# A change to a kernel

A Trainium2 kernel in Tile for eight cores. Each change is traced through the code before it is run; then its result is given, and at the end why.

## The inputs

From the reference program:

~~~python
kernel_name = 'mk_cond_seq_d1_seqx_r4_d685b3'
~~~

The reference program's inputs, by name, type and shape, before any split over the cores:

~~~text
x: bfloat16 [8, 256, 288]
cond_1152: bfloat16 [8, 288]
L0_cond_w_mod: bfloat16 [288, 1728]
L0_cond_b_mod: bfloat16 [1728]
L0_cond_w_qkv: bfloat16 [288, 864]
L0_cond_b_qkv: bfloat16 [864]
L0_cond_g_q: bfloat16 [18]
L0_cond_g_k: bfloat16 [18]
L0_cond_w_proj: bfloat16 [288, 288]
L0_cond_b_proj: bfloat16 [288]
L0_cond_w1: bfloat16 [288, 1152]
L0_cond_b1: bfloat16 [1152]
L0_cond_w2: bfloat16 [1152, 288]
L0_cond_b2: bfloat16 [288]
~~~

## The kernel

This version passes the check below.

~~~python
import math
from concourse import bass, mybir
from concourse.libnrt import PhysicalAddress, get_fabric, logical_to_physical_core_id
F32 = mybir.dt.float32
BF16 = mybir.dt.bfloat16
I32 = mybir.dt.int32
ALU = mybir.AluOpType
ACTF = mybir.ActivationFunctionType
AX = mybir.AxisListType
ET = mybir.EngineType
N_CORES = 8
H = 288
NH = 16
HD = 18
MLP = 1152
KC = 96
NM = MLP // 128
EPS = 1e-6
SAFE_BOUND = 64.0
WA = 2 * H + 32
def input_shard_spec():
    cores = ("core_a", "core_b", "hbm")
    return {"x": (cores, None, None), "cond_1152": (cores, None)}
def bc(ap, dim, n):
    ap = ap.unsqueeze(dim)
    shape = list(ap.shape)
    shape[dim] = n
    return ap.broadcast_to(shape)
def row(ap):
    return ap.rearrange("(o n) -> o n", o=1)
def kp(k):
    return KC + 1 if k == 2 else KC
def kernel(tc, ins, outs):
    nc = tc.nc
    with (
        tc.sbuf_pool(name="sb", bufs=1) as sb,
        tc.sbuf_pool(name="prob", bufs=3) as prob,
        tc.psum_pool(name="ps", bufs=1) as ps,
    ):
        body(tc, nc, ins, outs[0], sb, prob, ps)
def body(tc, nc, ins, out, sb, prob, ps):
    x = ins["x"]
    c = ins["cond_1152"]
    w_mod, b_mod = ins["L0_cond_w_mod"], ins["L0_cond_b_mod"]
    w_qkv, b_qkv = ins["L0_cond_w_qkv"], ins["L0_cond_b_qkv"]
    g_q, g_k = ins["L0_cond_g_q"], ins["L0_cond_g_k"]
    w_proj, b_proj = ins["L0_cond_w_proj"], ins["L0_cond_b_proj"]
    w1, b1 = ins["L0_cond_w1"], ins["L0_cond_b1"]
    w2, b2 = ins["L0_cond_w2"], ins["L0_cond_b2"]
    pe, dve, act, pool = nc.tensor, nc.vector, nc.scalar, nc.gpsimd
    def S(shape, dt, name):
        return sb.tile(shape, dt, name=name)
    def P(bank, name, shape, dt=F32):
        return ps.tile(list(shape), dt, name=name, offset=2048 * bank)
    tok = [slice(0, 128), slice(128, 256)]
    xs = S([128, 2, H], BF16, "xs")
    cT = S([KC, 3], BF16, "cT")
    gqk = S([1, 2, HD], BF16, "gqk")
    wm = S([KC + 1, 3, 6 * H], BF16, "wm")
    wq = S([KC + 1, 3, 3 * H], BF16, "wq")
    wp = S([73, 4, H], BF16, "wp")
    w1s = S([KC + 1, 3, MLP], BF16, "w1s")
    w2s = S([128, NM, H], BF16, "w2s")
    b2b = S([128, H], BF16, "b2b")
    w_mod_v = w_mod.rearrange("(k p) n -> p k n", p=KC)
    w_qkv_v = w_qkv.rearrange("(k p) n -> p k n", p=KC)
    nc.sync.dma_start(out=xs[:], in_=x.rearrange("o (t p) h -> p (o t) h", p=128))
    nc.sync.dma_start(out=wq[0:KC, :, 0 : 2 * H], in_=w_qkv_v[:, :, 0 : 2 * H])
    nc.sync.dma_start(out=wm[0:KC, :, 0:WA], in_=w_mod_v[:, :, 0:WA])
    nc.sync.dma_start(out=gqk[:, 0, :], in_=row(g_q))
    nc.sync.dma_start(out=gqk[:, 1, :], in_=row(g_k))
    nc.sync.dma_start(out=wq[0:KC, :, 2 * H :], in_=w_qkv_v[:, :, 2 * H :])
    nc.sync.dma_start(out=wm[0:KC, :, WA:], in_=w_mod_v[:, :, WA:])
    nc.sync.dma_start(out=wp[0:72], in_=w_proj.rearrange("(g m) n -> m g n", g=4))
    nc.sync.dma_start(out=w1s[0:KC], in_=w1.rearrange("(k p) n -> p k n", p=KC))
    nc.sync.dma_start(out=w2s[:], in_=w2.rearrange("(m p) n -> p m n", p=128))
    nc.sync.dma_start(out=wp[72:73, 3, :], in_=row(b_proj))
    nc.sync.dma_start(out=w1s[KC : KC + 1, 2, :], in_=row(b1))
    nc.sync.dma_start(out=b2b[:], in_=row(b2).broadcast_to([128, H]))
    eps = S([128, 1], F32, "eps")
    ident = S([128, 128], BF16, "ident")
    nhalf = S([128, NH], F32, "nhalf")
    mean128 = S([128, 128], BF16, "mean128")
    one1 = S([1, 1], F32, "one1")
    onec = S([KC, 1], F32, "onec")
    ebase = S([KC, 3], F32, "ebase")
    qk = S([128, 2, 2, 2, 8, 32], BF16, "qk")
    va = S([128, 2, NH, HD + 1], BF16, "va")
    xnT = [S([KC + 1, 3, 128], BF16, f"xnT{t}") for t in range(2)]
    xmT = [S([KC + 1, 3, 128], BF16, f"xmT{t}") for t in range(2)]
    oT = [S([128, 4, 128], BF16, f"oT{t}") for t in range(2)]
    sT = S([KC + 1, 3], BF16, "sT")
    sB = S([KC + 1, 3, 128], BF16, "sB")
    grow = S([1, 4, 32], F32, "grow")
    every = S([128, 2, N_CORES, H], BF16, "every")
    tiny = S([128, 1], F32, "tiny")
    with tc.manual_schedule(engines={ET.PE, ET.DVE, ET.Activation, ET.Pool}):
        with nc.allow_non_contiguous_dma(reason="288 elements"):
            act.dma_start(out=cT[:], in_=c.rearrange("o (k p) -> p (o k)", p=KC))
        dve.memset(mean128[:], 1.0 / 128.0)
        dve.memset(eps[:], EPS)
        dve.memset(one1[:], 1.0)
        act.activation(out=tiny[:], in_=eps[:], func=ACTF.Sqrt)
        act.dma_start(out=wq[KC : KC + 1, 2, :], in_=row(b_qkv))
        act.dma_start(out=wm[KC : KC + 1, 2, :], in_=row(b_mod))
        dve.memset(wq[KC : KC + 1, 0:2, 0 : 2 * H], 0.0)
        dve.memset(grow[:], 0.0)
        dve.memset(grow[:, :, 0:1], 1.0)
        pool.memset(ident[:], 1.0)
        pool.affine_select(
            out=ident[:], in_=ident[:], pattern=[[-1, 128]], compare_op=ALU.is_equal,
            fill=0.0, base=0, channel_multiplier=1,
        )
        pool.memset(ebase[:], math.e)
        pool.memset(sT[:], 1.0)
        pool.memset(nhalf[:], -0.5)
        pool.memset(onec[:], 1.0)
        for t in range(2):
            pool.memset(xnT[t][KC : KC + 1, 2, :], 1.0)
        dve.memset(qk[:].rearrange("p a b c d e -> p (a b c d e)"), 0.0)
        def keep_busy(n, dst, cols=512):
            for _ in range(n):
                pe.matmul(
                    dst[:, 0:cols], lhsT=mean128[:], rhs=bc(mean128[:], 1, 4)[:, 0 : cols // 128, :],
                    start=True, stop=True, skip_group_check=True,
                )
        busy = P(5, "busy", [128, 512])
        keep_busy(9, busy)
        st = S([128, 2, 6], F32, "st")
        mv = S([128, 2, 2], F32, "mv")
        sd = S([128, 2], F32, "sd")
        rs = S([128, 2], F32, "rs")
        nmr = S([128, 2], F32, "nmr")
        xc = [S([128, H], BF16, f"xc{t}") for t in range(2)]
        for t in range(2):
            dve.bn_stats(out=st[:, t, :], in_=xs[:, t, :])
        for t in range(2):
            dve.bn_aggr(out=mv[:, t, :], in_=st[:, t, :])
        act.activation(out=sd[:], in_=mv[:, :, 1], func=ACTF.Sqrt, bias=eps[:])
        nega = S([KC, 3], F32, "nega")
        ex = S([KC, 3], F32, "ex")
        sg = S([KC, 3], F32, "sg")
        pool.tensor_scalar(out=nega[:], in0=cT[:], scalar1=-1.0, scalar2=80.0, op0=ALU.mult, op1=ALU.min)
        pool.tensor_tensor(out=ex[:], in0=ebase[:], in1=nega[:], op=ALU.pow)
        dve.reciprocal(rs[:], sd[:])
        dve.tensor_scalar(out=ex[:], in0=ex[:], scalar1=1.0, scalar2=None, op0=ALU.add)
        dve.scalar_tensor_tensor(out=nmr[:], in0=mv[:, :, 0], scalar=-1.0, in1=rs[:], op0=ALU.mult, op1=ALU.mult)
        dve.reciprocal(sg[:], ex[:])
        act.activation(out=xc[1][:], in_=xs[:, 1, :], func=ACTF.Identity, bias=nmr[:, 1:2], scale=rs[:, 1:2])
        dve.tensor_scalar(
            out=xc[0][:], in0=xs[:, 0, :], scalar1=mv[:, 0, 0:1], scalar2=rs[:, 0:1], op0=ALU.subtract, op1=ALU.mult
        )
        dve.tensor_tensor(out=sT[0:KC], in0=sg[:], in1=cT[:], op=ALU.mult)
        xT_ps = [P(2 + t, f"xT{t}", [KC, 3, 128], BF16) for t in range(2)]
        def x_T(t):
            for k in range(3):
                pe.transpose(xT_ps[t][:, k, :], xc[t][:, k * KC : (k + 1) * KC], ident[:])
        x_T(0)
        wsum = S([KC + 1, 2, 3, 2, 8], F32, "wsum")
        wneg = S([KC + 1, 2, 3, 2, 8], BF16, "wneg")
        tree = S([KC + 1, 3, 8, 12], F32, "tree")
        def by_head(half, s):
            a = s * H + half * (H // 2)
            return wq[:, :, a : a + H // 2].rearrange("p k (g d) -> p k g d", d=HD)
        def means(half, s):
            dve.tensor_reduce(out=wsum[:, half, :, s], in_=by_head(half, s), axis=AX.X, op=ALU.add)
        def means_tree(half, s, wsum):
            w = by_head(half, s)
            pool.tensor_tensor(out=tree[:, :, :, 0:9], in0=w[:, :, :, 0:9], in1=w[:, :, :, 9:18], op=ALU.add)
            pool.tensor_tensor(out=tree[:, :, :, 9:12], in0=tree[:, :, :, 0:3], in1=tree[:, :, :, 3:6], op=ALU.add)
            pool.tensor_tensor(out=tree[:, :, :, 9:12], in0=tree[:, :, :, 9:12], in1=tree[:, :, :, 6:9], op=ALU.add)
            pool.tensor_tensor(out=tree[:, :, :, 9], in0=tree[:, :, :, 9], in1=tree[:, :, :, 10], op=ALU.add)
            pool.tensor_tensor(out=wsum[:, half, :, s], in0=tree[:, :, :, 9], in1=tree[:, :, :, 11], op=ALU.add)
        def means_scale(half, eng, wneg, wsum):
            eng.tensor_scalar(
                out=wneg[:, half].rearrange("p a b c -> p (a b c)"), in0=wsum[:, half].rearrange("p a b c -> p (a b c)"),
                scalar1=-1.0 / HD, scalar2=None, op0=ALU.mult,
            )
        means_tree(0, 0, wsum)
        means(0, 1)
        gg = S([1, HD], F32, "gg")
        gvec = S([128, 1], F32, "gvec")
        gmax = S([1, 1], F32, "gmax")
        unsafe = S([1, 1], I32, "unsafe")
        dve.scalar_tensor_tensor(
            out=gg[:], in0=gqk[:, 0, :], scalar=HD**-0.5, in1=gqk[:, 1, :], op0=ALU.mult, op1=ALU.mult
        )
        dve.tensor_reduce(out=gmax[:], in_=gg[:], axis=AX.X, op=ALU.max, apply_absolute_value=True)
        dve.tensor_copy(grow[:, :, 1 : HD + 1], bc(gg[:], 1, 4))
        dve.tensor_scalar(
            out=unsafe[:], in0=gmax[:], scalar1=float(HD), scalar2=SAFE_BOUND, op0=ALU.mult, op1=ALU.is_gt
        )
        modv = S([KC, 12], F32, "modv")
        def mod_into(mp, j0):
            for j in range(6):
                a = (j0 + j) * KC
                w = min(128, 6 * H - a)
                for k in range(3):
                    pe.matmul(
                        mp[0:w, j : j + 1], lhsT=wm[0 : kp(k), k, a : a + w], rhs=sT[0 : kp(k), k : k + 1],
                        start=(k == 0), stop=(k == 2),
                    )
        def mod_evac(mp, dst):
            dve.tensor_copy(modv[:, dst : dst + 3], mp[0:KC, 0:3])
            dve.tensor_scalar(
                out=modv[:, dst + 3 : dst + 6], in0=mp[0:KC, 3:6], scalar1=1.0, scalar2=None, op0=ALU.add
            )
        mp = P(4, "mod_ps", [128, 6])
        mod_into(mp, 0)
        x_T(1)
        gv_ps = P(5, "gv_ps", [128, 1])
        pe.matmul(gv_ps[:], lhsT=grow[:].rearrange("p a b -> p (a b)"), rhs=one1[:], start=True, stop=True)
        busy = P(1, "busy2", [128, 512])
        keep_busy(1, busy)
        means_tree(1, 0, wsum)
        flag = nc.values_load(
            unsafe[0:1, 0:1], engines=(ET.PE, ET.Activation, ET.Pool), min_val=0, max_val=1,
            skip_runtime_bounds_check_because="is_gt writes 0 or 1",
        )
        mod_evac(mp, 0)
        def modulate(dst, src_ps, o, k, on_act):
            sc, sh = modv[:, o + 3 + k : o + 4 + k], modv[:, o + k : o + k + 1]
            if on_act:
                act.activation(out=dst[0:KC, k, :], in_=src_ps[:, k, :], func=ACTF.Identity, bias=sh, scale=sc)
            else:
                dve.tensor_scalar(
                    out=dst[0:KC, k, :], in0=src_ps[:, k, :], scalar1=sc, scalar2=sh, op0=ALU.mult, op1=ALU.add
                )
        for k in range(3):
            modulate(xnT[0], xT_ps[0], 0, k, False)
            modulate(xnT[1], xT_ps[1], 0, k, True)
        HH = H // 2
        sq = S([128, 2, 2, 2 * HH], F32, "sq")
        ss = S([128, 2, 2, NH], F32, "ss")
        sdk = S([128, 2, 2, NH], F32, "sdk")
        rqk = S([128, 2, 2, NH], F32, "rqk")
        def heads(ap):
            return ap.rearrange("p (h d) -> p h d", d=HD)
        def project(half, t, pq, wneg=wneg):
            for k in range(3):
                pe.matmul(
                    pq[:, 0:H].rearrange("p (s e) -> p s e", s=2), lhsT=xnT[t][0 : kp(k), k, :],
                    rhs=wq[0 : kp(k), k, 0 : 2 * H].rearrange("p (s a e) -> p s a e", s=2, a=2)[:, :, half],
                    start=(k == 0), stop=False,
                )
            for k in range(3):
                pe.matmul(
                    heads(pq[:, 0:H]), lhsT=xnT[t][0 : kp(k), k, :],
                    rhs=bc(wneg[0 : kp(k), half, k].rearrange("p s h -> p (s h)"), 2, HD), start=False, stop=(k == 2),
                )
        def sumsq(half, t):
            dve.tensor_reduce(out=ss[:, half, t], in_=heads(sq[:, half, t]), axis=AX.X, op=ALU.add)
        def normed(half, t, pq):
            dve.tensor_tensor(
                out=qk[:, half, t].rearrange("p s h d -> p (s h) d")[:, :, 1 : HD + 1],
                in0=heads(pq[:, 0:H]), in1=bc(rqk[:, half, t], 2, HD), op=ALU.mult,
            )
        kT = S([128, 4, 256], BF16, "kT")
        qT = S([128, 4, 256], BF16, "qT")
        def flip(half, t, bank, name):
            f = P(bank, name, [128, 2, 2, 128], BF16)
            for s in (1, 0):
                for g in range(2):
                    pe.transpose(
                        f[:, s, g, :], qk[:, half, t, s, 4 * g : 4 * g + 4, :].rearrange("p h d -> p (h d)"), ident[:]
                    )
            return f
        def evac_k(half, t, f):
            dve.tensor_scalar(
                out=kT[:, 2 * half : 2 * half + 2, tok[t]], in0=f[:, 1], scalar1=gvec[:], scalar2=None, op0=ALU.mult
            )
        def evac_q(half, t, f):
            dve.tensor_copy(qT[:, 2 * half : 2 * half + 2, tok[t]], f[:, 0])
        def fold(lo, hi, tmp, largest):
            if not largest:
                pool.tensor_tensor(out=lo, in0=lo, in1=hi, op=ALU.add)
                return
            pool.tensor_tensor(out=tmp, in0=hi, in1=lo, op=ALU.subtract)
            pool.tensor_scalar(out=tmp, in0=tmp, scalar1=0.0, scalar2=None, op0=ALU.max)
            pool.tensor_tensor(out=lo, in0=lo, in1=tmp, op=ALU.add)
        def halve(buf, n, largest, tmp=None):
            while n > 1:
                h = n // 2
                fold(buf[:, :, 0:h], buf[:, :, h : 2 * h], tmp[:, :, 0:h] if largest else None, largest)
                if n % 2:
                    fold(buf[:, :, 0:1], buf[:, :, 2 * h : n], tmp[:, :, 0:1] if largest else None, largest)
                n = h
        def fallback():
            fsq = S([128, NH, HD], F32, "fsq")
            fq = S([128, NH, HD], F32, "fq")
            fwsum = S([KC + 1, 2, 3, 2, 8], F32, "fwsum")
            fwneg = S([KC + 1, 2, 3, 2, 8], BF16, "fwneg")
            fsd = S([128, NH], F32, "fsd")
            frs = S([128, NH], F32, "frs")
            fs = S([128, 8, 256], F32, "fs")
            ft = S([128, 8, 128], F32, "ft")
            fg = S([128, 1], F32, "fg")
            act.activation(out=fg[:], in_=gv_ps[:], func=ACTF.Copy)
            for half in range(2):
                for s in range(2):
                    means_tree(half, s, fwsum)
                means_scale(half, pool, fwneg, fwsum)
                for t in range(2):
                    pq = P(6, f"f_{half}{t}", [128, 512])
                    project(half, t, pq, fwneg)
                    act.activation(out=fq[:], in_=heads(pq[:, 0:H]), func=ACTF.Copy)
                    pool.tensor_tensor(out=fsq[:], in0=fq[:], in1=fq[:], op=ALU.mult)
                    halve(fsq[:], HD, False)
                    pool.tensor_scalar(
                        out=fsd[:], in0=fsq[:, :, 0], scalar1=1.0 / HD, scalar2=EPS,
                        op0=ALU.mult, op1=ALU.add,
                    )
                    pool.tensor_tensor(out=frs[:], in0=fsd[:], in1=nhalf[:], op=ALU.pow)
                    pool.tensor_tensor(
                        out=qk[:, half, t].rearrange("p s h d -> p (s h) d")[:, :, 1 : HD + 1],
                        in0=fq[:], in1=bc(frs[:], 2, HD), op=ALU.mult,
                    )
                    f = flip(half, t, 7, f"f_f{half}{t}")
                    act.activation(out=kT[:, 2 * half : 2 * half + 2, tok[t]], in_=f[:, 1], func=ACTF.Copy, scale=fg[:])
                    act.activation(out=qT[:, 2 * half : 2 * half + 2, tok[t]], in_=f[:, 0], func=ACTF.Copy)
                for t in range(2):
                    for h in range(8):
                        g, j = 2 * half + h // 4, h % 4
                        fp = P(6 + h % 2, f"f_s{half}{t}{h}", [128, 512])
                        pe.matmul(
                            fp[:, 0:256], lhsT=qT[32 * j : 32 * j + 32, g, tok[t]],
                            rhs=kT[32 * j : 32 * j + 32, g, :], start=True, stop=True,
                        )
                        act.activation(out=fs[:, h, :], in_=fp[:, 0:256], func=ACTF.Copy)
                    halve(fs[:], 256, True, ft[:])
                    pool.tensor_scalar(
                        out=qk[:, half, t, 0, :, 0:1], in0=fs[:, :, 0:1], scalar1=-1.0, scalar2=None, op0=ALU.mult
                    )
        with tc.If(flag > 0, preferred_fallthrough_block=False):
            fallback()
        means_scale(0, dve, wneg, wsum)
        means(1, 1)
        means_scale(1, dve, wneg, wsum)
        dve.tensor_copy(gvec[:], gv_ps[:])
        pool.tensor_copy(sB[:], bc(sT[:], 2, 128))
        pool.memset(va[:, :, :, HD : HD + 1], 1.0)
        for t in range(2):
            pool.memset(oT[t][:], 1.0)
            pool.memset(xmT[t][KC : KC + 1, 2, :], 1.0)
        pq = {}
        def square(half, t):
            act.activation(out=sq[:, half, t], in_=pq[half, t][:, 0:H], func=ACTF.Square)
        def project_v(t, vp):
            for k in range(3):
                pe.matmul(
                    vp[:], lhsT=xnT[t][0 : kp(k), k, :], rhs=wq[0 : kp(k), k, 2 * H : 3 * H],
                    start=(k == 0), stop=(k == 2),
                )
        for half in range(2):
            for t in range(2):
                pq[half, t] = P(6 * half + t, f"pq{half}{t}", [128, 512])
                project(half, t, pq[half, t])
        vm = [P(4 + t, f"vm_ps{t}", [128, 512]) for t in range(2)]
        vp = [v[:, 0:H] for v in vm]
        mp2 = vm[0][:, 384:390]
        mod_into(mp2, 9)
        project_v(0, vp[0])
        project_v(1, vp[1])
        def root(half):
            act.activation(out=sdk[:, half], in_=ss[:, half], func=ACTF.Sqrt, bias=eps[:], scale=1.0 / HD)
        square(0, 0)
        sumsq(0, 0)
        square(0, 1)
        sumsq(0, 1)
        square(1, 0)
        root(0)
        sumsq(1, 0)
        square(1, 1)
        dve.reciprocal(rqk[:, 0], sdk[:, 0])
        act.activation(out=modv[:, 6:9], in_=mp2[0:KC, 0:3], func=ACTF.Copy)
        act.activation(out=modv[:, 9:12], in_=mp2[0:KC, 3:6], func=ACTF.Identity, bias=onec[:])
        sumsq(1, 1)
        root(1)
        act.activation(out=tiny[:], in_=eps[:], func=ACTF.Exp)
        normed(0, 0, pq[0, 0])
        normed(0, 1, pq[0, 1])
        flA = [flip(0, 0, 0, "fA0")]
        flA.append(flip(0, 1, 1, "fA1"))
        dve.reciprocal(rqk[:, 1], sdk[:, 1])
        evac_k(0, 0, flA[0])
        evac_q(0, 0, flA[0])
        evac_k(0, 1, flA[1])
        busy = P(2, "busy1", [128, 512])
        keep_busy(2, busy)
        act.activation(out=va[:, 0, :, 0:HD], in_=heads(vp[0][:]), func=ACTF.Copy)
        act.activation(out=va[:, 1, :, 0:HD], in_=heads(vp[1][:]), func=ACTF.Copy)
        for t in range(2):
            normed(1, t, pq[1, t])
        steps = [(t, g) for t in range(2) for g in range(4)]
        s_all = P(2, "s_all", [128, 4, 2, 2, 128])
        sp, pt, op, ob_ps = {}, {}, {}, {}
        def spare(n, tile, lo, cols=192):
            for _ in range(n):
                pe.matmul(
                    tile[:, lo : lo + cols], lhsT=mean128[:], rhs=bc(mean128[:, 0:64], 1, 3)[:, 0 : cols // 64, :],
                    start=True, stop=True, skip_group_check=True,
                )
        def scores(n):
            t, g = steps[n]
            for kt in range(2):
                for j in range(4):
                    pe.matmul(
                        s_all[:, j, n % 2, kt, :], lhsT=kT[32 * j : 32 * j + 32, g, tok[kt]],
                        rhs=qT[32 * j : 32 * j + 32, g, tok[t]], start=True, stop=True, skip_group_check=True,
                    )
        def expo(n):
            pt[n] = prob.tile([128, 4, 2, 128], BF16, name="pt")
            act.activation(out=pt[n][:], in_=s_all[:, :, n % 2], func=ACTF.Exp)
        def attend_tile(t, lo, hi, bank):
            ob_ps[bank] = P(bank, f"o_ps{t}{lo}", [128, 512])
            for i in range(lo, hi):
                a = 4 * (i - lo) * (HD + 1)
                op[t, i] = ob_ps[bank][:, a : a + 4 * (HD + 1)].rearrange("p (a e) -> p a e", e=HD + 1)
            op[t, lo, hi] = ob_ps[bank][:, 0 : 4 * (hi - lo) * (HD + 1)].rearrange("p (a e) -> p a e", e=HD + 1)
        def attend(n):
            t, g = steps[n]
            for j in range(4):
                for kt in range(2):
                    pe.matmul(
                        op[t, g][:, j, :], lhsT=pt[n][:, j, kt, :], rhs=va[:, kt, 4 * g + j, :],
                        start=(kt == 0), stop=(kt == 1),
                    )
        rec = [S([128, NH], F32, f"rec{t}") for t in range(2)]
        on = [S([128, NH, HD], BF16, f"on{t}") for t in range(2)]
        def normalise(t, lo, hi):
            r = slice(4 * lo, 4 * hi)
            o = op[t, lo, hi]
            dve.reciprocal(rec[t][:, r], o[:, :, HD])
            dve.tensor_tensor(out=on[t][:, r], in0=o[:, :, 0:HD], in1=bc(rec[t][:, r], 2, HD), op=ALU.mult)
        def out_T(t, lo, hi, bank):
            f = P(bank, f"oT_ps{t}{lo}", [72, hi - lo, 128], BF16)
            for i in range(lo, hi):
                pe.transpose(f[:, i - lo, :], on[t][:, 4 * i : 4 * i + 4].rearrange("p h d -> p (h d)"), ident[:])
            return f
        def out_evac(t, lo, hi, f):
            dve.tensor_copy(oT[t][0:72, lo:hi], f[:])
        x1 = {}
        def residual(t):
            x1[t] = P(6 + t, f"x1_{t}", [128, 512])
            pe.matmul(x1[t][:, 0:H], lhsT=ident[:], rhs=xs[:, t, :], start=True, stop=False, skip_group_check=True)
        def proj(t, lo, hi):
            for k in range(lo, hi):
                n = 73 if k == 3 else 72
                pe.matmul(
                    x1[t][:, 0:H], lhsT=oT[t][0:n, k, :], rhs=wp[0:n, k, :],
                    start=False, stop=(k == 3), skip_group_check=True,
                )
        st2 = [S([128, 6], F32, f"st2{t}") for t in range(2)]
        mv2 = [S([128, 2], F32, f"mv2{t}") for t in range(2)]
        rs2 = [S([128, 1], F32, f"rs2{t}") for t in range(2)]
        xc2 = [S([128, H], BF16, f"xc2{t}") for t in range(2)]
        dg = [S([128, 128], BF16, f"dg{t}") for t in range(2)]
        def norm2_stats(t):
            dve.bn_stats(out=st2[t][:], in_=x1[t][:, 0:H])
            dve.bn_aggr(out=mv2[t][:], in_=st2[t][:])
            dve.tensor_scalar(out=rs2[t][:], in0=mv2[t][:, 1:2], scalar1=EPS, scalar2=None, op0=ALU.add)
            pool.tensor_tensor(out=rs2[t][:], in0=rs2[t][:], in1=nhalf[:, 0:1], op=ALU.pow)
        def norm2_xc(t):
            dve.tensor_scalar(
                out=xc2[t][:], in0=x1[t][:, 0:H], scalar1=mv2[t][:, 0:1], scalar2=None, op0=ALU.subtract
            )
        def norm2_diag(t):
            dve.tensor_scalar(out=dg[t][:], in0=ident[:], scalar1=rs2[t][:], scalar2=None, op0=ALU.mult)
        def mlp_T(t, banks, on_act):
            f = [P(b, f"xT2_{t}{i}", [KC, 3, 128]) for i, b in enumerate(banks)]
            order = (2, 0, 1) if on_act else (0, 1, 2)
            for k in order:
                pe.matmul(
                    f[k // 2 if on_act else 0][:, k, :], lhsT=xc2[t][:, k * KC : (k + 1) * KC], rhs=dg[t][:],
                    start=True, stop=True,
                )
            return f
        def mlp_mod(t, f, on_act):
            order = (2, 0, 1) if on_act else (0, 1, 2)
            for k in order:
                dst, src = xmT[t][0:KC, k, :], f[k // 2 if on_act else 0][:, k, :]
                sc, sh = modv[:, 9 + k : 10 + k], modv[:, 6 + k : 7 + k]
                if on_act and k == 2:
                    act.activation(out=dst, in_=src, func=ACTF.Identity, bias=sh, scale=sc)
                else:
                    dve.tensor_scalar(out=dst, in0=src, scalar1=sc, scalar2=sh, op0=ALU.mult, op1=ALU.add)
        hT = [S([128, NM, 128], BF16, f"hT{t}") for t in range(2)]
        hp = {}
        def up(t, i, bank):
            hp[t, i] = P(bank, f"h_ps{t}{i}", [128, 3, 128])
            for m in range(3):
                for k in range(3):
                    pe.matmul(
                        hp[t, i][:, m, :], lhsT=w1s[0 : kp(k), k, (3 * i + m) * 128 : (3 * i + m + 1) * 128],
                        rhs=xmT[t][0 : kp(k), k, :], start=(k == 0), stop=(k == 2),
                    )
        def gelu(t, i):
            act.activation(out=hT[t][:, 3 * i : 3 * i + 3, :], in_=hp[t, i][:], func=ACTF.Gelu_apprx_tanh)
        ob = [S([128, H], BF16, f"ob{t}") for t in range(2)]
        def down_bias(t):
            pe.matmul(x1[t][:, 0:H], lhsT=mean128[:], rhs=b2b[:], start=False, stop=False, skip_group_check=True)
        def down(t, i):
            for m in range(3 * i, 3 * i + 3):
                pe.matmul(
                    x1[t][:, 0:H], lhsT=hT[t][:, m, :], rhs=w2s[:, m, :],
                    start=False, stop=(m == NM - 1), skip_group_check=True,
                )
        gate = S([128, 2, H], BF16, "gate")
        def gates(i, j0, bank):
            gp = P(bank, f"gate_ps{i}", [128, H])
            for k in range(3):
                pe.matmul(
                    gp[:], lhsT=sB[0 : kp(k), k, :], rhs=wm[0 : kp(k), k, j0 * H : (j0 + 1) * H],
                    start=(k == 0), stop=(k == 2),
                )
            return gp
        def warm(n, bank):
            spare(n, ob_ps[bank], 304)
        def gate_w2(eng, lo, hi):
            for m in range(lo, hi):
                eng.tensor_tensor(out=w2s[:, m, :], in0=w2s[:, m, :], in1=gate[:, 1, :], op=ALU.mult)
        scores(0)
        expo(0)
        fl = [flip(1, 0, 6, "fB0")]
        scores(1)
        expo(1)
        attend_tile(0, 0, 3, 0)
        fl.append(flip(1, 1, 7, "fB1"))
        evac_k(1, 0, fl[0])
        evac_q(1, 0, fl[0])
        evac_k(1, 1, fl[1])
        gp0 = gates(0, 2, 6)
        evac_q(1, 1, fl[1])
        evac_q(0, 1, flA[1])
        scores(2)
        expo(2)
        scores(3)
        expo(3)
        attend(0)
        gp1 = gates(1, 5, 7)
        dve.tensor_copy(gate[:, 0, :], gp0[:])
        dve.tensor_copy(gate[:, 1, :], gp1[:])
        dve.tensor_tensor(out=wp[0:72, 0:3], in0=wp[0:72, 0:3], in1=bc(gate[0:72, 0, :], 1, 3), op=ALU.mult)
        gate_w2(pool, 0, 5)
        scores(4)
        expo(4)
        attend(1)
        attend(2)
        normalise(0, 0, 3)
        attend_tile(1, 0, 2, 1)
        attend_tile(0, 3, 4, 7)
        scores(5)
        expo(5)
        attend(3)
        residual(0)
        warm(1, 1)
        f0 = out_T(0, 0, 3, 0)
        dve.tensor_tensor(out=wp[0:73, 3], in0=wp[0:73, 3], in1=gate[0:73, 0, :], op=ALU.mult)
        normalise(0, 3, 4)
        out_evac(0, 0, 3, f0)
        scores(6)
        expo(6)
        attend(4)
        f0 = out_T(0, 3, 4, 0)
        out_evac(0, 3, 4, f0)
        proj(0, 0, 4)
        scores(7)
        expo(7)
        attend(5)
        norm2_stats(0)
        attend_tile(1, 2, 4, 0)
        warm(2, 1)
        attend(6)
        residual(1)
        norm2_xc(0)
        normalise(1, 0, 2)
        warm(3, 0)
        act.activation(out=tiny[:], in_=eps[:], func=ACTF.Gelu_apprx_tanh)
        attend(7)
        fill = P(5, "fill", [128, 512])
        keep_busy(2, fill)
        norm2_diag(0)
        xf = mlp_T(0, (2, 3), True)
        normalise(1, 2, 4)
        f1 = out_T(1, 0, 4, 1)
        mlp_mod(0, xf, True)
        act.activation(out=oT[1][0:72, :], in_=f1[:], func=ACTF.Copy)
        gate_w2(pool, 5, 6)
        up(0, 0, 4)
        gelu(0, 0)
        proj(1, 0, 4)
        norm2_stats(1)
        gate_w2(dve, 6, NM)
        norm2_xc(1)
        pool.tensor_tensor(out=b2b[:], in0=b2b[:], in1=gate[:, 1, :], op=ALU.mult)
        norm2_diag(1)
        up(0, 1, 5)
        gelu(0, 1)
        up(0, 2, 2)
        gelu(0, 2)
        down(0, 0)
        down(0, 1)
        xf = mlp_T(1, (0, 3), True)
        mlp_mod(1, xf, True)
        down_bias(1)
        down(0, 2)
        up(1, 0, 4)
        gelu(1, 0)
        dve.tensor_tensor(out=ob[0][:], in0=x1[0][:, 0:H], in1=b2b[:], op=ALU.add)
        up(1, 1, 5)
        gelu(1, 1)
        up(1, 2, 2)
        gelu(1, 2)
        for i in range(3):
            down(1, i)
        act.activation(out=ob[1][:], in_=x1[1][:, 0:H], func=ACTF.Copy)
    out_v = out.rearrange("r (t p) h -> p t r h", p=128)
    with tc.collective(replica_groups=[list(range(N_CORES))], shared_outs=[every[:]], sems=2) as cc:
        for arm in tc.SwitchCoreId([ET.Pool, ET.SP]):
            rank = arm.logical % 8
            def peer(r):
                phys = logical_to_physical_core_id(arm.logical - rank + r, arm.node_id_4)
                return PhysicalAddress.from_phys(phys, node_id=arm.node_id_4)
            def mask(a, b):
                return get_fabric().get_dma_mask(a.rid, int(a.se_id), b.rid, int(b.se_id))
            if rank == 0:
                n_eng = sum(bin(mask(peer(r), arm.pa)).count("1") for r in range(1, N_CORES))
                cc.wait_entry_barrier(synchronizes=[every[:]])
                for t in range(2):
                    nc.sync.dma_start(out=out_v[:, t, 0, :], in_=ob[t][:])
                    cc.wait_inc(cc.sems[t], n_eng, acquire=[every[:, t, 1:, :]])
                    nc.sync.dma_start(out=out_v[:, t, 1:, :], in_=every[:, t, 1:, :])
            else:
                dst = peer(0)
                for t in range(2):
                    cc.remote_dma(
                        every[:, t, rank, :], ob[t][:], remote_sem=cc.sems[t],
                        pid=dst.pnc, routing_id=dst.rid, dma_engine_mask=mask(arm.pa, dst),
                    )
~~~

## The check

Each version is built for the chip and then run in the instruction-level simulator with its race detector on. The run must end, and the outputs must be finite and agree with the reference within bounds. A version can fail by a data race, a semaphore race, a deadlock, NaN or inf, wrong values, a read of memory that it has not written, or a refusal by the build. The simulator fills memory that was never written with NaN and refuses most reads of bytes that still belong to an earlier tile. Tile gives a tile its slot at its first write; tiles of one tag take their slots in the order in which the code first writes them, while other ready work may be reordered; a deadlock over slots is found when the kernel is built.

## Change 1, to the kernel above

~~~diff
--- before.py
+++ after.py
@@ -392,7 +392,6 @@
         for t in range(2):
             normed(1, t, pq[1, t])
         steps = [(t, g) for t in range(2) for g in range(4)]
-        s_all = P(2, "s_all", [128, 4, 2, 2, 128])
         sp, pt, op, ob_ps = {}, {}, {}, {}
         def spare(n, tile, lo, cols=192):
             for _ in range(n):
@@ -402,15 +401,16 @@
                 )
         def scores(n):
             t, g = steps[n]
+            sp[n] = P(2 + 2 * (n % 2), f"s_ps{n}", [128, 4, 2, 128])
             for kt in range(2):
                 for j in range(4):
                     pe.matmul(
-                        s_all[:, j, n % 2, kt, :], lhsT=kT[32 * j : 32 * j + 32, g, tok[kt]],
+                        sp[n][:, j, kt, :], lhsT=kT[32 * j : 32 * j + 32, g, tok[kt]],
                         rhs=qT[32 * j : 32 * j + 32, g, tok[t]], start=True, stop=True, skip_group_check=True,
                     )
         def expo(n):
             pt[n] = prob.tile([128, 4, 2, 128], BF16, name="pt")
-            act.activation(out=pt[n][:], in_=s_all[:, :, n % 2], func=ACTF.Exp)
+            act.activation(out=pt[n][:], in_=sp[n][:], func=ACTF.Exp)
         def attend_tile(t, lo, hi, bank):
             ob_ps[bank] = P(bank, f"o_ps{t}{lo}", [128, 512])
             for i in range(lo, hi):
~~~

### Trace

1. The diff, hunk by hunk.
 - Hunk 1 removes `s_all = P(2, "s_all", [128, 4, 2, 2, 128])`, one float32 PSUM tile from bank 2.
 - Hunk 2, in `scores`, adds `sp[n] = P(2 + 2 * (n % 2), f"s_ps{n}", [128, 4, 2, 128])` and moves the matmul output to `sp[n][:, j, kt, :]`.
 - Hunk 2, in `expo`, moves the read to `sp[n][:]`. Eight new tiles, `s_ps0` to `s_ps7`, take the place of one.

2. Sizes. The old tile held 4·2·2·128·4 = 8192 bytes per partition, banks 2 to 5. Its j stride was 2·2·128·4 = 2048 bytes, so head j lay alone in bank 2+j, with the two parities and two kt in that bank. The new tile holds 4·2·128·4 = 4096 bytes. Even n takes banks 2 and 3, odd n takes banks 4 and 5. The total footprint is the same, and nothing reaches banks 6, 7, 0 or 1.

3. Does any single matmul output cross a bank? Output (j, kt) starts at 1024·j + 512·kt and is 512 bytes long. The starts are 0, 512, 1024, 1536, 2048 and so on, so none crosses 2048.

4. Who owned these banks before? `sp[0]` follows `xT_ps` (last read by `modulate`) and `busy1` in bank 2. `sp[1]` follows `vm` in banks 4 and 5, read by the two `va` copies and by the `modv[:, 6:9]` and `modv[:, 9:12]` copies. All those readers are issued before `scores(0)`, so each release can be met without any later score.

5. Can the slots deadlock? On PE the order is scores 0, flip, scores 1, flip, `gates`, scores 2. `scores(2)` needs banks 2 and 3 back, which is `expo(0)` on ScalarE. `expo(0)` needs only `scores(0)` and a `prob` slot. For n = 3, `expo(3)` needs the slot of `pt[0]`, freed by `attend(0)`; that follows `scores(3)` on PE and does not need `expo(3)`. At the end, `scores(7)` waits for `expo(5)`, issued earlier. `mlp_T(0, (2, 3), True)` waits for `expo(6)`, and `fill` in bank 5 waits for `expo(7)`. No cycle appears.

6. Is every byte that `expo` reads written? The loops cover kt 0 and 1 and j 0 to 3: eight blocks of 128 columns, all 1024 float32 of the tile. The output `pt[n]` has the same shape, [128, 4, 2, 128]. `sp` exists as a dict before `scores` runs. Names and values are complete.

7. Does `start=True` harm a neighbour block? It clears the has_written bits of the bank, not the data, and no score block accumulates. The values stay.

8. Which row tiles write one bank? The operands are `kT[32 * j : 32 * j + 32, g, tok[kt]]` and `qT[32 * j : 32 * j + 32, g, tok[t]]`, with K = 32. Each j is therefore its own row group: rows 0, 32, 64, 96. First trip, n = 0, kt = 0:
 - j = 0 writes bank 2, bytes 0–511, from row 0.
 - j = 1 writes bank 2, bytes 1024–1535, from row 32.
 - j = 2 and j = 3 write bank 3 from rows 64 and 96.
 For n = 3 the pairs fall in banks 4 and 5; for n = 7 likewise.

9. Is anything placed between j = 0 and j = 1? They are consecutive on PE, with disjoint row groups and all 128 output partitions each. The Trainium skill's tensor engine page says matmuls in distinct row groups run concurrently, starting about 4 ns apart. In-order completion does not keep their streams apart.

10. Does the framework order them? Both go to one tile from TensorE, where only queue order holds. The Trainium skill's PSUM page says different row tiles may not access one bank at the same time, that software must keep them apart, and that two such writes into one bank and quadrant raised the collision error. Disjoint columns do not help. No line between the two matmuls waits.

11. Did the removed layout avoid this? In `s_all`, consecutive j went to banks 2, 3, 4, 5, and a bank was revisited only by the same row group. In `fallback`, j alternates banks 6 and 7, and reuse of a bank passes through a new tile and so the ScalarE copy. Only the changed lines put two row groups in one bank with no wait.

12. ScalarE against PE: `expo(0)` reads banks 2 and 3 while `scores(1)` writes 4 and 5, so that pair becomes cleaner than before. It does not touch the conflict inside one `scores` call.

13. Weighing. Slots, coverage and values hold. The j = 0 / j = 1 pair, and the j = 2 / j = 3 pair, conflict in every `scores` call, first in `scores(0)` on bank 2. The forecast is a PSUM bank conflict between unordered TensorE writes, reported as a data race. What remains for a pass is a detector that takes PE's queue order as enough.

Verdict before the run: it fails with a data race (chance of passing: 20 in 100).

### Result

The version failed with a data race.

~~~text
concourse.bass_interp.WorkerRaceCondition: Worker process crashed during simulation: 1 (exit code 1), 2 (exit code 1), 3 (exit code 1), 4 (exit code 1), 5 (exit code 1), 6 (exit code 1), 7 (exit code 1), 8 (exit code 1)
Worker 1 raised bass_rust.PsumBankConflict: PSUM bank conflict (core 0): PE WRITE(s_ps0_718) and the earlier PE WRITE(s_ps0_718) both use PSUM bank 2, partitions 0-31, and nothing orders them: the earlier instruction is PE instruction #187 and engine PE is only synchronized with PE instructions through #185. PSUM collision: two Tensor Engine matmuls from different row tiles (stationary operands at SBUF partitions 0 and 32, tiling mode 32x128) write the same PSUM bank quadrant (partitions 0-127 and 0-127) without ordering. The PE array runs different row tiles of one tiling mode concurrently; o [cut]
Prior Instruction I-719 :  PE Matmult wait:S[PE_88]>=165 out=[dt.float32@s_ps0_718_set:[[1024, 128], [1, 128]]] in=[dt.bfloat16@qT_272_set:[[1024, 32], [1, 128]], dt.bfloat16@kT_271_set:[[1024, 32], [1, 128]]] start_tensor_calc=True stop_tensor_calc=True tile_size=(32, 128) tile_position=(0, 0) ldweights=False  layer=timed_kernel
Current Instruction I-720 :  PE Matmult out=[dt.float32@s_ps0_718_set+256:[[1024, 128], [1, 128]]] in=[dt.bfloat16@qT_272_set+32768:[[1024, 32], [1, 128]], dt.bfloat16@kT_271_set+32768:[[1024, 32], [1, 128]]] start_tensor_calc=True stop_tensor_calc=True tile_size=(32, 128) tile_position=(32, 0) ldweights=False  layer=timed_kernel
Prior Instruction Traceback:
File "kernel.py", line 40, in kernel
body(tc, nc, ins, outs[0], sb, prob, ps)
File "kernel.py", line 522, in body
scores(0)
File "kernel.py", line 407, in scores
pe.matmul(
~~~

## Why change 1 failed

Another version passed the same check. Against the failing version (the hunks that bear on the fault; 4 others are left out):

~~~diff
--- before.py
+++ after.py
@@ -391,7 +394,7 @@
         act.activation(out=va[:, 1, :, 0:HD], in_=heads(vp[1][:]), func=ACTF.Copy)
         for t in range(2):
             normed(1, t, pq[1, t])
-        steps = [(t, g) for t in range(2) for g in range(4)]
+        steps = [(t, gp, jp) for t in range(2) for gp in range(2) for jp in range(2)]
         sp, pt, op, ob_ps = {}, {}, {}, {}
         def spare(n, tile, lo, cols=192):
             for _ in range(n):
@@ -400,16 +403,18 @@
                     start=True, stop=True, skip_group_check=True,
                 )
         def scores(n):
-            t, g = steps[n]
-            sp[n] = P(2 + 2 * (n % 2), f"s_ps{n}", [128, 4, 2, 128])
+            t, gp, jp = steps[n]
+            sp[n] = P(2 + 2 * (n % 2), f"s_ps{n}", [128, 2, 2, 2, 128])
             for kt in range(2):
-                for j in range(4):
-                    pe.matmul(
-                        sp[n][:, j, kt, :], lhsT=kT[32 * j : 32 * j + 32, g, tok[kt]],
-                        rhs=qT[32 * j : 32 * j + 32, g, tok[t]], start=True, stop=True, skip_group_check=True,
-                    )
+                for gi in range(2):
+                    for ji in range(2):
+                        j, g = 2 * jp + ji, 2 * gp + gi
+                        pe.matmul(
+                            sp[n][:, ji, gi, kt, :], lhsT=kT[32 * j : 32 * j + 32, g, tok[kt]],
+                            rhs=qT[32 * j : 32 * j + 32, g, tok[t]], start=True, stop=True,
+                        )
         def expo(n):
-            pt[n] = prob.tile([128, 4, 2, 128], BF16, name="pt")
+            pt[n] = prob.tile([128, 2, 2, 2, 128], BF16, name="pt")
             act.activation(out=pt[n][:], in_=sp[n][:], func=ACTF.Exp)
         def attend_tile(t, lo, hi, bank):
             ob_ps[bank] = P(bank, f"o_ps{t}{lo}", [128, 512])
@@ -418,13 +423,15 @@
                 op[t, i] = ob_ps[bank][:, a : a + 4 * (HD + 1)].rearrange("p (a e) -> p a e", e=HD + 1)
             op[t, lo, hi] = ob_ps[bank][:, 0 : 4 * (hi - lo) * (HD + 1)].rearrange("p (a e) -> p a e", e=HD + 1)
         def attend(n):
-            t, g = steps[n]
-            for j in range(4):
-                for kt in range(2):
-                    pe.matmul(
-                        op[t, g][:, j, :], lhsT=pt[n][:, j, kt, :], rhs=va[:, kt, 4 * g + j, :],
-                        start=(kt == 0), stop=(kt == 1),
-                    )
+            t, gp, jp = steps[n]
+            for ji in range(2):
+                for gi in range(2):
+                    h = 8 * gp + 4 * gi + 2 * jp + ji
+                    for kt in range(2):
+                        pe.matmul(
+                            op[t, 2 * gp + jp][:, 2 * gi + ji, :], lhsT=pt[n][:, ji, gi, kt, :], rhs=va[:, kt, h, :],
+                            start=(kt == 0), stop=(kt == 1),
+                        )
         rec = [S([128, NH], F32, f"rec{t}") for t in range(2)]
         on = [S([128, NH, HD], BF16, f"on{t}") for t in range(2)]
         def normalise(t, lo, hi):
~~~

In `scores`, the new tile `[128, 4, 2, 128]` of float32 gives each head j 1024 bytes, so for even n heads j = 0 and j = 1 share bank 2, and j = 2 and j = 3 share bank 3; for odd n the same pairs share banks 4 and 5. The operands `kT[32 * j : 32 * j + 32, ...]` put each j in its own row tile.

In `scores(0)` at kt = 0, I-719 writes from row tile (0, 0). I-720, at `+256` elements or 1024 bytes, writes the same bank from (32, 0). The message finds PE synchronized only through #185, while the earlier write is #187.

The deciding rule is in the PSUM page and the message alike: different row tiles of one tiling mode may not write one bank × quadrant at once, and software must order them. Queue order does not. The passing kernel's `s_all` had a j stride of 2048 bytes, which gave each row tile its own bank.

The repair shapes the tile `[128, 2, 2, 2, 128]` with `ji` outermost at 2048 bytes. Each bank then holds one j, and its four blocks are two groups times two kt. That is a cure. `attend` follows the new order.

A chip would be harmed: the PSUM page measured error 1004 for such writes at four or more columns, and these write 128.

The trace in hindsight. Steps 8 to 10 decided it: they name bank 2, rows 0 and 32, and the missing wait, and the message names the same pair. The result settles the doubt left in step 13: the detector does not take PE's queue order as enough between row tiles. The second pair, j = 2 and j = 3 in bank 3, follows by the same arithmetic, but the run stopped at the first. The finding of step 5, that the slots do not deadlock, is borne out by the build, where such a deadlock would be found; the run itself stopped in `scores(0)`, so the coverage and values of the later trips were not tested.

To carry over. When a change alters the shape or bank of a PSUM tile written by matmuls with K = 32 operands at different start partitions, work out the bank of each row tile. Two row tiles of one tiling mode in one bank and quadrant need ordering even though both run on TensorE and write disjoint columns.
